# A change to a kernel

A Trainium2 kernel in raw Bass. Each change is traced through the code before it is run; then its result is given, and at the end why.

## The inputs

The reference program's inputs, by name, type and shape:

~~~text
x: float32 [1250, 512]
src: int32 [41250]
dst: int32 [41250]
L0_gnn_W1_l: float32 [512, 512]
L0_gnn_b1: float32 [512]
L0_gnn_W1_r: float32 [512, 512]
L0_gnn_W2_l: float32 [512, 512]
L0_gnn_b2: float32 [512]
L0_gnn_W2_r: float32 [512, 512]
L0_ffn_router_w1: float32 [128, 512]
L0_ffn_router_b1: float32 [128]
L0_ffn_router_w2: float32 [8, 128]
L0_ffn_router_b2: float32 [8]
L0_ffn_norm_s_w: float32 [512]
L0_ffn_norm_s_b: float32 [512]
L0_ffn_norm_t_w: float32 [512]
L0_ffn_norm_t_b: float32 [512]
L0_ffn_sp_in_w: float32 [4, 1536, 512]
L0_ffn_sp_in_b: float32 [4, 1536]
L0_ffn_sp_out_w: float32 [4, 512, 512]
L0_ffn_sp_out_b: float32 [4, 512]
L0_ffn_tq_w: float32 [4, 512, 512]
L0_ffn_tq_b: float32 [4, 512]
L0_ffn_tk_w: float32 [4, 512, 512]
L0_ffn_tk_b: float32 [4, 512]
L0_ffn_tv_w: float32 [4, 512, 512]
L0_ffn_tv_b: float32 [4, 512]
L0_ffn_tp_w: float32 [4, 512, 512]
L0_ffn_tp_b: float32 [4, 512]
L0_ffn_cross_in_w: float32 [1536, 512]
L0_ffn_cross_in_b: float32 [1536]
L0_ffn_cross_out_w: float32 [512, 512]
L0_ffn_cross_out_b: float32 [512]
L0_ffn_norm_mlp_w: float32 [512]
L0_ffn_norm_mlp_b: float32 [512]
L0_ffn_mlp_w1: float32 [2048, 512]
L0_ffn_mlp_b1: float32 [2048]
L0_ffn_mlp_w2: float32 [512, 2048]
L0_ffn_mlp_b2: float32 [512]
~~~

## The kernel

This version passes the check below. Parts that the changes do not touch are left out, as marked.

~~~python
from collections import namedtuple
from contextlib import ExitStack
import concourse.bass as bass
from concourse import mybir
F32 = mybir.dt.float32
F32R = mybir.dt.float32r
BF16 = mybir.dt.bfloat16
I32 = mybir.dt.int32
ALU = mybir.AluOpType
ACT = mybir.ActivationFunctionType
AX = mybir.AxisListType
ds = bass.ds
T, D, H, HD, NEXP = 1250, 512, 8, 64, 4
P = 125
NT = T // P
KC = D // 128
# ... lines 17 to 35 stand in the diff
UNIT = {n: 4 * i for i, n in enumerate(ORDER)}
UNIT["mlp"] = 4 * len(ORDER)
G0, S0 = 0, 16
T0 = S0 + 16 * NEXP
# ... lines 40 to 42 left out
def Sems(make, prefix, names):
    names = names.split()
    return namedtuple(prefix, names)(*[make(f"{prefix}_{n}") for n in names])
class Chain:
    def __init__(self, eng, sem, base=0):
        self.eng, self.sem, self.base, self.n = eng, sem, base, 0
    def __call__(self, ins):
        self.n += 1
        ins.then_inc(self.sem, 1)
        self.eng.wait_ge(self.sem, self.base + self.n)
class Attn:
# ... lines 54 to 57 left out
        self.cols = [P * b for b in self.blocks]
# ... lines 59 to 72 left out
        self.links = half if causal else full
# ... lines 74 to 80 left out
    def group(self, hp, g):
        return self.groups0 + 2 * HG * (hp + 1) + g + 1
def gnn_ffn_program(nc, x, src, dst, weights, qkv_bias, out_bias, row_bias, ln_cols, mlp_b1,
                    router_w1, router_w2, router_b1, router_b2, out):
    with ExitStack() as ctx:
        def sb(name, shape, dt=F32):
# ... lines 87 to 93 stand in the diff
        w_lo = sb("w_lo", [128, 4, 512], F32R)
        TB = sb("TB", [128, 3, 512])
        brow = sb("brow", [128, 512])
        ident = sb("ident", [128, 128])
        ones = sb("ones", [128, HD])
        ones_r = sb("ones_r", [128, 2], F32R)
        bcol = sb("bcol", [128, 12])
# ... lines 101 to 107 left out
        mr1 = sb("mr1", [128, NT, 2])
        rcnt = sb("rcnt", [128, NT, 1])
        cntm = sb("cntm", [128, 2])
        ngm = sb("ngm", [128, 2])
        rs = sb("rs", [128, 2, 4])
        rr = sb("rr", [128, 2])
        rt = sb("rt", [128, 48])
# ... lines 115 to 123 stand in the diff
        def rows(a):
# ... lines 125 to 135 stand in the diff
        d_i = eview(375, 375, EQ).bitcast(I32)
        s_f = eview(750, 375, EQ)
        d_f = eview(1125, 375, EQ)
        h_f = eview(1500, 375, EQ)
# ... lines 140 to 157 stand in the diff
        PB = F[:, 15120:17620].rearrange("p (b t) -> p b t", b=2)
        ACC = rows(F[:, 0:5120])
        XL = rows(F[:, 4880:10000])
        YL = V
        w1r = F[:, 15120:15632]
        w2r = F[:, 15632:15640]
        prow = F[0:1, 15700:16212]
# ... lines 165 to 167 left out
        X0 = (cols(R[:, 0:5000]), cols(R[:, 5000:10000]))
# ... lines 169 to 178 left out
        PT = [R[0:P, 5040 * p:5040 * p + 5040]
              .rearrange("p (g c s t) -> p g c s t", g=2, c=NT, s=2) for p in range(2)]
        mm_d = nc.dram_tensor("mm_d", [2, EC], F32, kind="Internal").ap()
        x1_d = nc.dram_tensor("x1_d", [NT, P, D], F32, kind="Internal").ap()
# ... lines 183 to 194 stand in the diff
        ln0, ln2, ln3 = (Sems(sem, n, ln_names) for n in ("lnx", "lnz", "lnm"))
        y_norm, y_ready = sem("y_norm"), sem("y_ready")
        x_in = [sem(f"x_in{i}") for i in range(3)]
        ln1 = Sems(sem, "h", "nrm tr ev lk")
        sp = {n: Sems(sem, "cut_" + n, names) for n, names in
              dict(x="hi lo", h="hi lo", s="val hi lo", os="hi lo", t="val hi lo st0 st1", ot="hi lo", oc="hi lo",
                   m="hi lo").items()}
        pj = {n: Sems(sem, "prod_" + n, names) for n, names in
              dict(g="ps a v", qk="a", v="ps v", u="a v t", uc="ps v", m1="a v t", m2="ps a v").items()}
# ... lines 204 to 212 stand in the diff
        row_in, row_free, xr_in, qc_st, qc_in, zt_in, x1_st, fin, out_st, biasq, pad_ok, mask_ok, ysum, zt_st, held = (
            sem(n) for n in ("row_in", "row_free", "xr_in", "qc_st", "qc_in", "zt_in", "x1_st", "fin", "out_st",
                             "biasq", "pad_ok", "mask_ok", "ysum", "zt_st", "held"))
        block = ctx.enter_context(nc.Block())
        @block.sync
        def _(eng):
            def load_units(unit, count, dram):
                for j in range(count):
                    if not isinstance(unit, int) or unit + j >= 2:
                        eng.wait_ge(w_split, 2 * (unit + j) - 2)
                    eng.dma_start(w_raw[:, j % 2, :], weights[ds(dram + j, 1), :, :].rearrange("a p c -> p (a c)")
                                  ).then_inc(w_in[j % 2], 16)
            def load_row(n, row):
                if n:
                    eng.wait_ge(row_free, n)
                eng.dma_start(brow[0:P, :], row_bias[ds(row, 1), :].to_broadcast([P, D])).then_inc(row_in, 16)
# ... lines 229 to 245 left out
            for n, (lo, hi) in enumerate(X_LOADS):
                eng.dma_start(XA[0:P, lo:hi, :], x[lo:hi, :, :].rearrange("i p f -> p i f")).then_inc(x_in[n], 16)
            eng.dma_start(lncol[:], ln_cols).then_inc(small_in, 16)
            eng.dma_start(b1col[:], mlp_b1).then_inc(small_in, 16)
            eng.dma_start(rt[:, 0:1], router_b1).then_inc(small_in, 16)
            eng.dma_start(rt[0:1, 8:16], router_b2).then_inc(small_in, 16)
            eng.wait_ge(e.mm, 2)
# ... lines 253 to 263 stand in the diff
            load_tiles(ln2, x)
            with eng.Fori(0, NT) as i:
                eng.wait_ge(ysum, i + 1)
                eng.dma_start(x1_d[ds(i, 1), :, :].rearrange("a p f -> p (a f)"),
                              RW[0:P, ds(i, 1), :].rearrange("p a f -> p (a f)")).then_inc(x1_st, 16)
# ... lines 269 to 275 left out
            eng.dma_start(bcol[:], qkv_bias[ds(e_s, 1), :, :].rearrange("a p c -> p (a c)")).then_inc(bcol_in[0], 16)
            eng.dma_start(ocol[:], out_bias[ds(e_s, 1), :, :].rearrange("a p c -> p (a c)")).then_inc(ocol_in[0], 16)
            load_row(2, e_s + ROWB["vs"])
            load_units(UNIT["qs"] + 2, 2, e_s * 16 + (S0 + 2))
            eng.dma_start(zt_d, ZT).then_inc(zt_st, 16)
# ... lines 281 to 321 left out
            eng.dma_start(XL[0:P], x1_d.rearrange("i p f -> p i f")).then_inc(ln3.src0, 16)
# ... lines 323 to 332 left out
        def _(eng):
            eng.memset(ident[:], 0.0).then_inc(const_ok, 1)
            eng.memset(ones[:], 1.0).then_inc(const_ok, 1)
            eng.memset(ones_r[:].bitcast(F32), 1.0).then_inc(const_ok, 1)
            eng.memset(eps_t[:], EPS).then_inc(const_ok, 1)
            eng.memset(zero[:], 0.0).then_inc(const_ok, 1)
# ... lines 339 to 351 stand in the diff
                if isinstance(u, int):
                    eng.wait_ge(w_in[s % 2], 16 * (u // 2 + 1))
                    if u >= 4:
                        eng.wait_ge(w_used, u - 3)
                else:
                    eng.wait_ge(w_in[s % 2], (u - s % 2) * 8 + 16)
                    eng.sem_inc(held, 1)
                    eng.wait_ge(w_used, u - 3)
                    eng.sem_inc(held, 1)
                hi_part(w_hi[:, s, :], w_raw[:, s % 2, :]).then_inc(w_split, 1)
                eng.wait_ge(w_split, 2 * u + 1)
                eng.tensor_tensor(w_lo[:, s, :], w_raw[:, s % 2, :], w_hi[:, s, :].bitcast(F32), ALU.subtract
                                  ).then_inc(w_split, 1)
            def cut_units(unit, end):
                for u in range(unit, end):
                    cut_unit(u, u % 4)
            def cut_heads(K):
                eng.sem_inc(A.scores, 2 * NT)
                with eng.Fori(0, H // 2) as hp:
                    for b in range(2):
# ... lines 372 to 380 left out
                        eng.sem_inc(held, 1)
# ... lines 382 to 386 left out
                        eng.tensor_tensor(KS[b][64:128, :], KS[b][64:128, :].bitcast(F32), KT[64:128, :].bitcast(F32),
                                          ALU.subtract).then_inc(A.cut, 1)
                        eng.wait_ge(A.cut, n0 + 5)
                        eng.wait_ge(A.pv, K.group(hp, HG * (b - 1) - 1))
                        eng.sem_inc(held, 1)
                        eng.wait_ge(pj["v"].v, NT * (K.turn + 1))
                        vh = V[0:P, :, ds(128 * hp + 64 * b, 64)]
                        eng.tensor_copy(VS[b][:, :, 0:64], vh).then_inc(A.cut, 1)
                        eng.wait_ge(A.cut, n0 + 6)
# ... lines 396 to 402 stand in the diff
            eng.wait_ge(mask_ok, 1)
            eng.affine_select(out=mask, in_=mask, compare_op=ALU.is_ge, fill=-1e30, base=0,
                              pattern=[[-1, P]], channel_multiplier=1).then_inc(mask_ok, 1)
            cut_heads(KT_)
            cut_units(UNIT["ut"], UNIT["uc"])
            cut_heads(KC_)
            cut_units(UNIT["uc"], UNIT["mlp"])
            eng.wait_ge(A.cut, 21 * H)
            eng.wait_ge(row_in, 16 * 6)
            eng.wait_ge(ln3.src0, 16)
            for i in range(NT):
# ... lines 414 to 417 left out
                eng.tensor_tensor(y, y, brow[0:P, :], ALU.add).then_inc(y_ready, 1)
            eng.wait_ge(y_ready, NT)
            eng.sem_inc(row_free, 1)
            for i in range(NT):
                tk = slice(P * i, P * i + P)
# ... lines 423 to 429 left out
        def _(eng):
            def three(to, ah, al, bh, bl, first, last):
                eng.matmul(to, ah, bh, start=first, stop=False)
                eng.matmul(to, al, bh, start=False, stop=False)
                return eng.matmul(to, ah, bl, start=False, stop=last)
            def turn(L, b, i, source=None):
# ... lines 436 to 441 left out
                ins.then_inc(L.tr, 1)
            def product_cols(J, unit, X, free, n0=0, k_ready=None, k0=0, last=None):
                for m in range(4):
                    eng.wait_ge(w_split, 2 * (unit + m) + 2)
                    if not isinstance(n0, int) or n0 + m >= 2:
                        eng.wait_ge(free, n0 + m - 1)
                    if last is not None and m < 2:
                        eng.wait_ge(last[0], last[1] - 1 + m)
                    for c, (lo, n) in enumerate(CHUNKS):
                        for k in range(KC):
                            if m == 0 and c == 0 and k_ready is not None:
                                eng.wait_ge(k_ready, k0 + k + 1)
                            wk = slice(128 * k, 128 * k + 128)
# ... lines 455 to 501 stand in the diff
                    eng.wait_ge(A.dv, i + 1)
                    to, cnt = ps[0:P, b, :], ps[0:P, 2 + b, 0:2]
                    def chunk_hi(h, c):
                        k = 5 * h + c
                        eng.matmul(to, AS[0][h][:, c, :], Y[0][0:P, k, :], start=(k == 0), stop=False)
                        ins = eng.matmul(to, AS[0][h][:, c, :], Y[1][0:P, k, :], start=False, stop=(k == NT - 1))
# ... lines 508 to 510 left out
                    for h in range(2):
                        eng.wait_ge(A.hi, 2 * i + h + 1)
                        chunk_hi(h, 0)
                        with eng.If(nlo > 0):
                            eng.wait_ge(A.lo, 2 * i + h + 1)
# ... lines 516 to 537 left out
            def scores(K, hp, n):
# ... lines 539 to 542 left out
                for c, (lo, w) in enumerate(CHUNKS):
# ... lines 544 to 549 left out
                    to = flat(n % 2)[0:P, lo:lo + w]
# ... lines 551 to 598 left out
            eng.wait_ge(const_ok, 6)
            eng.wait_ge(e.mm, 1)
            for bank, t in ((4, l_f), (5, k_f)):
                for j in range(EJ):
                    ins = eng.transpose(ps[0:P, bank, EQ * j:EQ * j + EQ], t[:, P * j:P * j + P], ident[0:EQ, 0:EQ])
# ... lines 604 to 619 stand in the diff
            eng.wait_ge(e.ev, 2)
            eng.matmul(ps[0:1, 4, :], ident[0:1, 1:2], brow[0:1, :], start=True, stop=False)
            aggregate(1, nlo)
            eng.matmul(ps[0:1, 4, :], ident[0:1, 1:2], brow[0:1, :], start=False, stop=True).then_inc(r.tr, 1)
            eng.wait_ge(r.row, 1)
            for k in range(KC):
                ins = eng.matmul(ps[:, 5, k:k + 1], prow[:, 128 * k:128 * k + 128], ones[0:1, 0:1], start=True, stop=True)
            ins.then_inc(r.tr, 1)
# ... lines 628 to 634 left out
            eng.matmul(ps[0:1, 5, 16:24], rt[:, 5:6], w2r, start=True, stop=True).then_inc(r.l, 1)
# ... lines 636 to 673 left out
        def _(eng):
# ... lines 675 to 687 left out
            def bias_cols(J, unit, dst_, bias, scale, n0=0):
                for m in range(4):
                    eng.wait_ge(w_used, unit + m + 1)
                    eng.activation(dst_[:, m, :], flat(m % 2)[:, 0:T], ACT.Identity, bias=bias[:, m:m + 1],
                                   scale=scale).then_inc(J.a, 1)
            def attend(K):
# ... lines 694 to 696 left out
                def exponentials(hp, n, between=None):
# ... lines 698 to 700 left out
                    for p, (lo, hi) in enumerate(((0, min(w, BANK)), (BANK, w))[:K.parts[n % (2 * NT)]]):
                        eng.activation(PB[0:P, n % 2, lo:hi], flat(n % 2)[0:P, lo:hi], ACT.Exp,
                                       bias=ngm[0:P, n % 2:n % 2 + 1], accum_out=rs[0:P, p, n % 4:n % 4 + 1]
# ... lines 704 to 745 left out
            def rows_hi(J, n0, first_i=0, end_i=NT):
                for i in range(first_i, end_i):
                    eng.wait_ge(J.ps, n0 + i + 1)
                    eng.activation(Y[0][0:P, i, :], ps[0:P, 6 + i % 2, :], ACT.Copy).then_inc(J.a, 1)
            def aggregate(layer):
# ... lines 751 to 764 left out
                with eng.Fori(0, NT // 2 - 1) as i2:
# ... lines 766 to 768 left out
                    stage(2 * i2 + 3)
                    finish(2 * i2 + 1, 1)
                    deviations(2 * i2 + 2, 0)
# ... lines 772 to 811 stand in the diff
            rows_hi(pj["g"], 2 * NT)
            aggregate(1)
            eng.wait_ge(r.tr, 1)
            eng.wait_ge(x1_st, 16 * NT)
            eng.activation(prow, ps[0:1, 4, :], ACT.Copy, scale=1.0 / T).then_inc(r.row, 1)
            eng.wait_ge(r.tr, 2)
            eng.activation(rt[:, 1:5], ps[:, 5, 0:4], ACT.Copy).then_inc(r.col, 1)
            eng.wait_ge(small_in, 64)
            eng.wait_ge(r.h, 1)
            eng.activation(rt[:, 5:6], ps[:, 5, 8:9], ACT.Gelu, bias=rt[:, 0:1]).then_inc(r.he, 1)
# ... lines 822 to 849 left out
            for i in range(NT + 2):
# ... lines 851 to 854 left out
                if i >= 2:
                    j = i - 2
                    eng.wait_ge(ln3.tr, j + 3)
# ... lines 858 to 860 left out
                    ins.then_inc(ln3.ev, 1)
            def mlp(q):
                for m in range(4):
                    eng.wait_ge(w_used, 8 * q + (UNIT["mlp"] + m + 1))
                    if not isinstance(q, int) or 4 * q + m >= 2:
                        eng.wait_ge(pj["m1"].t, 4 * q + m - 1)
                    b1 = b1col[:, m:m + 1] if isinstance(q, int) else b1col[:, ds(4 * q + m, 1)]
                    eng.activation(PB[:, m % 2, :], flat(m % 2)[:, 0:T], ACT.Gelu, bias=b1).then_inc(pj["m1"].a, 1)
            mlp(0)
            with eng.Fori(1, NQ) as q:
                mlp(q)
# ... lines 872 to 879 stand in the diff
            eng.tensor_copy(s_f, s_i).then_inc(e.lk, 1)
            eng.tensor_copy(d_f, d_i).then_inc(e.lk, 1)
            link.n = 2
            eng.wait_ge(e.lk, 2)
            link(eng.tensor_scalar(h_f, s_f, float(P), None, ALU.is_ge))
            for j in range(2, NT):
                link(eng.scalar_tensor_tensor(out=h_f, in0=s_f, scalar=float(P * j), in1=h_f, op0=ALU.is_ge, op1=ALU.add))
            link(eng.scalar_tensor_tensor(out=l_f, in0=h_f, scalar=float(P), in1=s_f, op0=ALU.mult, op1=ALU.subtract))
            eng.scalar_tensor_tensor(out=k_f, in0=d_f, scalar=float(NT), in1=h_f, op0=ALU.mult, op1=ALU.add
                                     ).then_inc(e.mm, 1)
            d3 = d_f.rearrange("q (j p) -> q j p", j=EJ)
            link(eng.tensor_reduce(out=mm2[:, 0:3], in_=d3, op=ALU.min, axis=AX.X))
            eng.tensor_reduce(out=mm2[:, 3:6], in_=d3, op=ALU.max, axis=AX.X).then_inc(e.mm, 1)
            def stat(L, b, source, c):
                eng.sem_inc(held, 1)
                c(eng.bn_stats(stats[0:P, b, :], source))
                eng.sem_inc(held, 1)
                eng.bn_aggr(mv[0:P, b, :], stats[0:P, b, :]).then_inc(L.var, 1)
            c = Chain(eng, ln0.lk)
            for i in range(NT + 1):
                if i < NT:
                    for n, (lo, hi) in enumerate(X_LOADS):
                        if i == lo:
                            eng.wait_ge(x_in[n], 16)
                    stat(ln0, i % 2, XA[0:P, i, :], c)
                if i:
                    b = (i - 1) % 2
                    eng.wait_ge(ln0.std, i)
# ... lines 908 to 929 stand in the diff
                    eng.tensor_tensor(X[1][:, k, :], get(k), X[0][:, k, :].bitcast(F32), ALU.subtract).then_inc(S.lo, 1)
            def cut_affine(S, w, b, X, stored=False):
                for k in range(KC):
                    if k >= 2 and stored:
                        eng.wait_ge((S.st0, S.st1)[k % 2], 16)
                    if k >= 2:
                        eng.wait_ge(S.lo, k - 1)
                    eng.tensor_scalar(PB[:, k % 2, :], ZT[:, k, :], lncol[:, w, k:k + 1], lncol[:, b, k:k + 1],
                                      ALU.mult, ALU.add).then_inc(S.val, 1)
                    if k:
                        lo_affine(S, X, k - 1)
                lo_affine(S, X, KC - 1)
            def lo_affine(S, X, k):
                eng.wait_ge(S.hi, k + 1)
                eng.tensor_tensor(X[1][:, k, :], PB[:, k % 2, :], X[0][:, k, :].bitcast(F32), ALU.subtract
# ... lines 945 to 962 stand in the diff
                A, L = ag[layer], (ln1, ln2)[layer]
                def stage_lo(i):
                    with eng.If(nlo > 0):
                        for h in range(2):
                            eng.wait_ge(A.hi, 2 * i + h + 1)
                            eng.tensor_tensor(AS[1][h], AT[0:P, 5 * h:5 * h + 5, ds(i * P, P)], AS[0][h].bitcast(F32),
                                              ALU.subtract).then_inc(A.lo, 1)
                def finish(i, b):
# ... lines 971 to 974 left out
                    if layer == 0:
                        c(eng.tensor_scalar(cntm[0:P, b:b + 1], ps[0:P, 2 + b, 0:1], 1.0, None, ALU.max))
                        c(eng.reciprocal(rc, cntm[0:P, b:b + 1]))
                        eng.wait_ge(L.tr, i + 1)
# ... lines 979 to 992 left out
                    eng.tensor_copy(m1[:, 1:2], sd[0:P, b, 1:2]).then_inc(L.lk, 1)
                    eng.tensor_scalar(TB[0:P, b, :], rw, mv[0:P, b, 0:1], sd[0:P, b, 1:2],
                                      ALU.subtract, ALU.mult).then_inc(ysum, 1)
# ... lines 996 to 1000 left out
                    eng.wait_ge(L.tr, i + 2)
                    eng.tensor_scalar(TB[0:P, 2, :], TB[0:P, b, :], mv[0:P, b, 0:1], sd[0:P, b, 1:2],
                                      ALU.subtract, ALU.mult).then_inc(L.nrm, 1)
                stage_lo(0)
                with eng.Fori(0, NT // 2 - 1) as i2:
                    for b in range(2):
                        stage_lo(2 * i2 + b + 1)
                        finish(2 * i2 + b, b)
# ... lines 1009 to 1045 stand in the diff
            rows_lo(pj["g"], NT)
            rows_bias(pj["g"], RW, 3 * NT, 2)
            aggregate(1, nlo)
            eng.wait_ge(r.l, 1)
            link = Chain(eng, r.lk)
            link(eng.tensor_tensor(rt[0:1, 24:32], ps[0:1, 5, 16:24], rt[0:1, 8:16], ALU.add))
            for j in range(2):
# ... lines 1053 to 1057 left out
                eng.tensor_scalar(idx_i[0:1, j:j + 1], rt[0:1, 33:34], -1.0, 4.0, ALU.mult, ALU.add).then_inc(r.i, 1)
            def scaled_bias(n, came):
                eng.wait_ge(came, 16)
                eng.tensor_scalar(bcol_q[:], bcol[:, 0:4], SCALE, None, ALU.mult).then_inc(biasq, 1)
            def attend(K):
# ... lines 1063 to 1071 left out
                def greatest(c, n):
# ... lines 1073 to 1077 left out
                    eng.tensor_reduce(out=ngm[0:P, n % 2:n % 2 + 1], in_=flat(n % 2)[0:P, 0:K.cols[i]], op=ALU.max,
                                      axis=AX.X, negate=True).then_inc(A.negmax, 1)
# ... lines 1080 to 1169 left out
            J = pj["uc"]
# ... lines 1171 to 1186 left out
            def lo_tile(i):
                tk = slice(P * i, P * i + P)
# ... lines 1189 to 1234 left out
def kernel(**inputs):
# ... lines 1236 to 1259 left out
    row_bias = [a["L0_gnn_b1"], a["L0_gnn_b2"]] + [f["sp_in_b"][n][2 * D:] for n in range(NEXP)]
# ... lines 1261 to 1287 left out
~~~

## The check

Each version is built for the chip and then run in the instruction-level simulator with its race detector on. The run must end, and the outputs must be finite and agree with the reference within bounds. A version can fail by a data race, a semaphore race, a deadlock, NaN or inf, wrong values, a read of memory that it has not written, or a refusal by the build. The simulator fills memory that was never written with NaN and refuses most reads of bytes that still belong to an earlier tile.

## Change 1, to the kernel above

~~~diff
--- before.py
+++ after.py
@@ -17,19 +17,20 @@
 E = 41250
 EC = E // P
 EQ, EJ = 110, 3
-WD = 25
-NW = T // WD
+EG = 4
+NG = -(-EC // EG)
+EP = EG * NG
+WD = 20
 WK = WD * NT
+TA = T + WD
+LAG = 2
 EPS = 1e-5
 SCALE = float(HD) ** -0.5
 BANK = 512
 CHUNKS = [(0, 512), (512, 512), (1024, 226)]
-EG = 4
-EP = -(-EC // EG) * EG
 EA = 2
-RING = 2
+RING = 4
 X_LOADS = [(0, 2), (2, 5), (5, NT)]
-SEG = 5
 HG = NT // 2
 NQ = 4
 ORDER = ["g1l", "g1r", "g2l", "g2r", "qs", "ks", "vs", "us", "qc", "qt", "kt", "vt", "ut", "kc", "vc", "uc"]
@@ -87,7 +88,7 @@
             return ctx.enter_context(nc.sbuf_tensor(name, shape, dt))
         def sem(name):
             return ctx.enter_context(nc.semaphore(name))
-        F = sb("F", [128, 22620])
+        F = sb("F", [128, 22820])
         R = sb("R", [128, 22740], F32R)
         w_raw = sb("w_raw", [128, 2, 512])
         w_hi = sb("w_hi", [128, 4, 512], F32R)
@@ -115,9 +116,7 @@
         eps_t = sb("eps_t", [128, 1])
         zero = sb("zero", [128, 1])
         idx_i = sb("idx_i", [1, 2], I32)
-        win = sb("win", [1, NW], I32)
-        wide = sb("wide", [1, NW + 1])
-        many = sb("many", [1, 1], I32)
+        flags = sb("flags", [1, 2], I32)
         ps = ctx.enter_context(nc.psum_tensor("ps", [128, 8, BANK], F32))
         def flat(a):
             return ps[:, 3 * a:3 * a + 3, :].rearrange("p a b -> p (a b)")
@@ -125,11 +124,11 @@
             return a.rearrange("p (i f) -> p i f", i=NT)
         def cols(a):
             return a.rearrange("p (k t) -> p k t", k=KC)
-        AT = F[:, 0:12500].rearrange("p (h d) -> p h d", h=NT)
-        RW = rows(F[:, 12500:17620])
-        ZT = cols(F[:, 17620:22620])
+        AT = F[:, 0:NT * TA].rearrange("p (h d) -> p h d", h=NT)
+        RW = rows(F[:, 12700:17820])
+        ZT = cols(F[:, 17820:22820])
         XA = rows(F[:, 0:5120])
-        e_base = 12500
+        e_base = 12700
         def eview(off, n, parts=P):
             return F[0:parts, e_base + off:e_base + off + n]
         s_i = eview(0, 375, EQ).bitcast(I32)
@@ -140,18 +139,25 @@
         l_f = eview(0, 375, EQ)
         k_f = eview(375, 375, EQ)
         mm2 = eview(1875, 6, EQ)
-        loT = eview(1882, EP)
-        keyT = eview(2214, EP)
-        wcol = eview(2546, 8, NW)
-        woff = eview(2554, NW)
-        iota_b = eview(2604, 128).bitcast(BF16)
-        zero_b = eview(2732, 125).bitcast(BF16)
-        oh_key = eview(2858, RING * EG * 125).bitcast(BF16).rearrange("p (r g c) -> p r g c", r=RING, g=EG)
-        oh_lo = eview(3858, RING * EG * 64).bitcast(BF16).rearrange("p (r g c) -> p r g c", r=RING, g=EG)
-        dbc = eview(2858, 2 * EC, NW)
-        msk = eview(3518, EC, NW)
-        cid = eview(4370, EP, NW)
-        sq_lo = eview(4370, RING * EG * 64).bitcast(BF16).rearrange("p (r g c) -> p r g c", r=RING, g=EG)
+        dbc = eview(1882, 2 * EP, P).rearrange("p (m c) -> p m c", m=2)
+        tb = TB[:, :, :].rearrange("p a b -> p (a b)")
+        loT = tb[0:P, 0:EP]
+        keyT = tb[0:P, EP:2 * EP]
+        iota_b = tb[0:P, 2 * EP:2 * EP + 100].bitcast(BF16)
+        lowest = tb[0:P, 764:764 + NG]
+        highest = tb[0:P, 848:848 + NG]
+        ten = tb[0:P, 932:932 + NG]
+        first_d = tb[0:1, 1016:1016 + NG].bitcast(I32)
+        spans = tb[0:1, 1100:1100 + NG]
+        above = tb[0:1, 1184:1184 + NG - 8]
+        top = tb[0:1, 1268:1270]
+        z_base = 17820
+        def zview(off, r, g, c):
+            return (F[0:P, z_base + off:z_base + off + r * g * c // 2].bitcast(BF16)
+                    .rearrange("p (r g c) -> p r g c", r=r, g=g))
+        oh_key = zview(0, RING, EG, WK)
+        oh_lo = zview(RING * EG * WK // 2, RING, EG, 128)
+        sq_lo = zview(RING * EG * (WK + 128) // 2, 2, EA, 128)
         QK = F[:, 0:10000].rearrange("p (j m t) -> p j m t", j=2, m=KC)
         V = rows(F[:, 10000:15120])
         XR = cols(F[:, 10000:15000])
@@ -183,12 +189,9 @@
         zt_d = nc.dram_tensor("zt_d", [128, KC, T], F32, kind="Internal").ap()
         xt_d = nc.dram_tensor("xt_d", [128, KC, T], F32, kind="Internal").ap()
         qc_d = nc.dram_tensor("qc_d", [128, KC, T], F32, kind="Internal").ap()
-        def groups_of(eng, w):
-            both = eng.value_load(win[0:1, ds(w, 1)], min_val=1, max_val=128 * (EP // EG - 1) + EP // EG)
-            why = "VectorE packs group numbers below EP / EG into both"
-            first = nc.s_assert_within(eng.snap(both >> 7), 0, EP // EG - 1, skip_runtime_bounds_check_because=why)
-            end = nc.s_assert_within(eng.snap(both & 127), 1, EP // EG, skip_runtime_bounds_check_because=why)
-            return first, end
+        def passes(eng):
+            widest = eng.value_load(flags[0:1, 1:2], min_val=0, max_val=T - 1)
+            return eng.snap((widest * 205) >> 12)
         const_ok, small_in, w_split, w_used = (sem(n) for n in ("const_ok", "small_in", "w_split", "w_used"))
         w_in = [sem("w_in0"), sem("w_in1")]
         ln_names = "src0 src1 var std nrm tr ev lk"
@@ -204,9 +207,11 @@
         A = Sems(sem, "att", "qin0 qin1 cut scores negmax exp tr hi lo pv diag bc bot post lk")
         KS_, KT_, KC_ = Attn(0, False), Attn(1, True), Attn(2, False)
         ag = [Sems(sem, f"agg{n}", "hi lo pe cnt dv") for n in range(2)]
-        e = Sems(sem, "edge", "in_ lk tr mm mmd mmi w win ev many")
-        key_ready, lo_sq, lo_ready, oh_used, at_ready, at_free = (
-            sem(n) for n in ("key_ready", "lo_sq", "lo_ready", "oh_used", "at_ready", "at_free"))
+        e = Sems(sem, "edge", "in_ lk tr mm mmd mmi base flags ev")
+        key_ready, lo_sq, lo_ready, oh_used, at_zero, at_added = (
+            sem(n) for n in ("key_ready", "lo_sq", "lo_ready", "oh_used", "at_zero", "at_added"))
+        far = Sems(sem, "far", "lk ready used added")
+        at_done = sem("at_done")
         r = Sems(sem, "router", "in_ sums row tr col h he l i lk")
         bcol_in = [sem(f"bcol_in{i}") for i in range(4)]
         ocol_in = [sem(f"ocol_in{i}") for i in range(2)]
@@ -253,11 +258,8 @@
             eng.dma_start(mm_d.rearrange("m (q j) -> q m j", j=EJ), mm2.rearrange("q (m j) -> q m j", m=2)
                           ).then_inc(e.mmd, 16)
             eng.wait_ge(e.mmd, 16)
-            eng.dma_start(dbc, mm_d.rearrange("m c -> (m c)").unsqueeze(0).to_broadcast([NW, 2 * EC])
-                          ).then_inc(e.mmi, 16)
-            eng.wait_ge(e.w, 2)
-            eng.dma_start(win[:, :].unsqueeze(2), wcol[:, 7:8].bitcast(I32)).then_inc(e.win, 16)
-            eng.dma_start(wide[:, 0:NW].unsqueeze(2), wcol[:, 6:7]).then_inc(e.win, 16)
+            for m in range(2):
+                eng.dma_start(dbc[:, m, 0:EC], mm_d[m:m + 1, :].to_broadcast([P, EC])).then_inc(e.mmi, 16)
             load_row(0, ROWB["g1"])
             load_units(0, 16, G0)
             load_row(1, ROWB["g2"])
@@ -339,13 +341,14 @@
             eng.wait_ge(const_ok, 1)
             eng.affine_select(out=ident[:], in_=ident[:], compare_op=ALU.not_equal, fill=1.0, base=0,
                               pattern=[[-1, 128]], channel_multiplier=1).then_inc(const_ok, 1)
-            for t, step, count, per_partition in ((iota_b[:, 0:250], 1, 250, 0), (woff, WK, NW, 0), (cid, 1, EP // EG, 0),
-                                                  (wcol[:, 0:1], 1, 1, WD), (rt[0:1, 16:20], -1, 4, 0)):
-                eng.iota(t, pattern=[[step, count]] + ([[0, EG]] if t is cid else []), base=4 if step < 0 else 0, channel_multiplier=per_partition,
+            for t, step, count in ((iota_b, 1, WK), (rt[0:1, 16:20], -1, 4)):
+                eng.iota(t, pattern=[[step, count]], base=4 if step < 0 else 0, channel_multiplier=0,
                          allow_small_or_imprecise_dtypes=True).then_inc(const_ok, 1)
-            eng.memset(zero_b, 0.0).then_inc(const_ok, 1)
             eng.memset(loT[:, EC:EP], 0.0).then_inc(const_ok, 1)
             eng.memset(keyT[:, EC:EP], -1.0).then_inc(const_ok, 1)
+            eng.memset(dbc[:, 0, EC:EP], float(T)).then_inc(const_ok, 1)
+            eng.memset(dbc[:, 1, EC:EP], -1.0).then_inc(const_ok, 1)
+            eng.memset(F[0:P, 5120:NT * TA], 0.0).then_inc(at_zero, 1)
             def hi_part(to, a):
                 return eng.tensor_tensor(to, a, zero[0:to.shape[0], :].to_broadcast(list(to.shape)), ALU.add)
             def cut_unit(u, s):
@@ -396,7 +399,11 @@
                         eng.sem_inc(held, 1)
                         eng.tensor_tensor(VS[b][:, :, 64:128], vh, VS[b][:, :, 0:64].bitcast(F32), ALU.subtract
                                           ).then_inc(A.cut, 1)
-            cut_units(0, UNIT["us"])
+            eng.wait_ge(const_ok, 12)
+            cut_units(0, 4)
+            eng.wait_ge(ln0.tr, NT + 2)
+            eng.memset(F[0:P, 0:5120], 0.0).then_inc(at_zero, 1)
+            cut_units(4, UNIT["us"])
             cut_heads(KS_)
             cut_units(UNIT["us"], UNIT["ut"])
             eng.memset(mask, 0.0).then_inc(mask_ok, 1)
@@ -455,47 +462,51 @@
                             ins = three(flat(m % 2)[:, lo:lo + n], w_hi[:, m, wk], w_lo[:, m, wk],
                                         X[0][:, k, lo:lo + n], X[1][:, k, lo:lo + n], k == 0, k == KC - 1)
                     ins.then_inc(w_used, 1)
-            def product_tile(J, i, unit, X, free, n0=0, ready=None, k0=0):
-                if not isinstance(n0, int) or n0 + i >= 2:
+            def product_part(J, i, k, unit, X, free, n0=0, ready=None, k0=0):
+                if k == 0 and (not isinstance(n0, int) or n0 + i >= 2):
                     eng.wait_ge(free, n0 + i - 1)
                 tk = slice(P * i, P * i + P)
+                if i == 0:
+                    eng.wait_ge(w_split, 2 * (unit + k) + 2)
+                    if ready is not None:
+                        eng.wait_ge(ready, k0 + k + 1)
+                ins = three(ps[0:P, 6 + i % 2, :], X[0][:, k, tk], X[1][:, k, tk],
+                            w_hi[:, k, :], w_lo[:, k, :], k == 0, k == KC - 1)
+                if i == NT - 1 and k < KC - 1:
+                    ins.then_inc(w_used, 1)
+                if k == KC - 1:
+                    ins.then_inc(J.ps, 1)
+                    if i == NT - 1:
+                        eng.wait_ge(J.ps, n0 + NT)
+                        eng.sem_inc(w_used, 1)
+            def product_tile(J, i, unit, X, free, n0=0, ready=None, k0=0):
                 for k in range(KC):
-                    if i == 0:
-                        eng.wait_ge(w_split, 2 * (unit + k) + 2)
-                        if ready is not None:
-                            eng.wait_ge(ready, k0 + k + 1)
-                    ins = three(ps[0:P, 6 + i % 2, :], X[0][:, k, tk], X[1][:, k, tk],
-                                w_hi[:, k, :], w_lo[:, k, :], k == 0, k == KC - 1)
-                    if i == NT - 1 and k < KC - 1:
-                        ins.then_inc(w_used, 1)
-                ins.then_inc(J.ps, 1)
-                if i == NT - 1:
-                    eng.wait_ge(J.ps, n0 + NT)
-                    eng.sem_inc(w_used, 1)
+                    product_part(J, i, k, unit, X, free, n0, ready, k0)
             def product_rows(J, unit, X, free, n0=0, ready=None):
                 for i in range(NT):
                     product_tile(J, i, unit, X, free, n0, ready)
-            pair = eng.alloc_register("pair")
-            def adjacency(first_w2, end_w2):
-                with eng.Fori(first_w2, end_w2) as w2:
-                    for j in range(2):
-                        w = 2 * w2 + j
-                        acc = ps[:, j, 0:WK]
-                        first, end = groups_of(eng, w)
-                        eng.wait_ge(at_free, w + 1)
-                        eng.matmul(acc, zero_b[:, 0:128], zero_b[:, 0:WK], start=True, stop=False)
-                        with eng.Fori(first, end):
-                            now = eng.snap(pair)
-                            slot = eng.snap(now & (RING - 1))
-                            eng.wait_ge(lo_ready, now + 1)
-                            eng.wait_ge(key_ready, now + 1)
-                            for g in range(EG):
-                                ins = eng.matmul(acc, oh_lo[:, ds(slot, 1), g, :].rearrange("p a c -> p (a c)"),
-                                                 oh_key[:, ds(slot, 1), g, :].rearrange("p a c -> p (a c)"),
-                                                 start=False, stop=False)
-                            ins.then_inc(oh_used, 1)
-                            eng.reg_add(pair, pair, 1)
-                        eng.matmul(acc, zero_b[:, 0:128], zero_b[:, 0:WK], start=False, stop=True).then_inc(at_ready, 1)
+            def group(g):
+                eng.wait_ge(lo_ready, g + 1)
+                eng.wait_ge(key_ready, g + 1)
+                if g >= 4:
+                    eng.wait_ge(at_added, g - 3)
+                for c in range(EG):
+                    ins = eng.matmul(ps[:, g % 4, 0:WK], oh_lo[:, g % RING, c, :], oh_key[:, g % RING, c, :],
+                                     start=(c == 0), stop=(c == EG - 1))
+                ins.then_inc(oh_used, 1)
+            def far_groups(extra):
+                done = eng.alloc_register("far_done")
+                eng.reg_mov(done, 0)
+                with eng.If(extra > 0):
+                    with eng.Fori(0, extra):
+                        with eng.Fori(0, NG):
+                            now = eng.snap(done)
+                            eng.wait_ge(far.ready, now + 1)
+                            for c in range(EG):
+                                ins = eng.matmul(ps[:, 0, 0:WK], oh_lo[:, 0, c, :], oh_key[:, 0, c, :],
+                                                 start=(c == 0), stop=(c == EG - 1))
+                            ins.then_inc(far.used, 1)
+                            eng.reg_add(done, done, 1)
             def aggregate(layer, nlo):
                 L, A = (ln1, ln2)[layer], ag[layer]
                 def sums(i, b):
@@ -604,16 +615,16 @@
             ins.then_inc(e.tr, 1)
             for i in range(NT):
                 turn(ln0, i % 2, i, XA[0:P, i, :])
-            eng.wait_ge(const_ok, 14)
-            eng.wait_ge(e.win, 32)
-            eng.reg_mov(pair, 0)
-            for seg in range(SEG):
-                adjacency(NW // 2 // SEG * seg, NW // 2 // SEG * (seg + 1))
-                for i in range(NT // SEG * seg, NT // SEG * (seg + 1)):
-                    product_tile(pj["g"], i, UNIT["g1l"], X0, pj["g"].v, ready=sp["x"].lo)
-            product_rows(pj["g"], UNIT["g1r"], X0, pj["g"].v, n0=NT)
-            eng.wait_ge(e.many, 1)
-            nlo = eng.value_load(many[0:1, 0:1], min_val=0, max_val=1)
+            for g in range(NG):
+                group(g)
+                i, k = g // KC, g % KC
+                if i < NT:
+                    product_part(pj["g"], i, k, UNIT["g1l"], X0, pj["g"].v, ready=sp["x"].lo)
+                elif i < 2 * NT:
+                    product_part(pj["g"], i - NT, k, UNIT["g1r"], X0, pj["g"].v, n0=NT)
+            eng.wait_ge(e.flags, 2)
+            nlo = eng.value_load(flags[0:1, 0:1], min_val=0, max_val=1)
+            far_groups(passes(eng))
             aggregate(0, nlo)
             product_rows(pj["g"], UNIT["g2l"], X0, pj["g"].v, n0=2 * NT, ready=sp["h"].lo)
             product_rows(pj["g"], UNIT["g2r"], X0, pj["g"].v, n0=3 * NT)
@@ -772,40 +783,32 @@
                 finish(NT - 2, 0)
                 deviations(NT - 1, 1)
                 finish(NT - 1, 1)
-            pair = eng.alloc_register("pair")
-            eng.reg_mov(pair, 0)
-            def one_hots(w):
-                first, end = groups_of(eng, w)
-                with eng.Fori(first, end) as c:
-                    now = eng.snap(pair)
-                    slot = eng.snap(now & (RING - 1))
-                    eng.wait_ge(oh_used, now + 1)
-                    for g in range(EA):
-                        ins = eng.activation(sq_lo[:, ds(slot, 1), g, :].rearrange("p a c -> p (a c)"),
-                                             iota_b[:, 0:128], ACT.Square, bias=loT[:, ds(c * EG + g, 1)])
-                    ins.then_inc(lo_sq, 1)
-                    eng.wait_ge(lo_sq, now + 1)
-                    eng.activation(oh_lo[:, ds(slot, 1), 0:EA, :].rearrange("p a g c -> p (a g c)"),
-                                   sq_lo[:, ds(slot, 1), 0:EA, :].rearrange("p a g c -> p (a g c)"), ACT.Relu,
-                                   bias=ones[0:P, 0:1], scale=-1.0).then_inc(lo_ready, 1)
-                    eng.reg_add(pair, pair, 1)
-            def window_out(w, j):
-                eng.wait_ge(at_ready, w + 1)
-                eng.activation(AT[0:P, :, ds(w * WD, WD)],
-                               ps[0:P, j, 0:WK].rearrange("p (d h) -> p h d", h=NT), ACT.Copy).then_inc(at_free, 1)
-            eng.wait_ge(e.win, 32)
-            one_hots(0)
-            for seg in range(SEG):
-                w0, pairs = NW // SEG * seg, NW // SEG // 2 - (seg == SEG - 1)
-                with eng.Fori(0, pairs) as w2:
-                    for j in range(2):
-                        one_hots(2 * w2 + (w0 + j + 1))
-                        window_out(2 * w2 + (w0 + j), j)
-                if seg == SEG - 1:
-                    one_hots(NW - 1)
-                    window_out(NW - 2, 0)
-                    window_out(NW - 1, 1)
-                rows_hi(pj["g"], 0, NT // SEG * seg, NT // SEG * (seg + 1))
+            def squares(g):
+                if g >= 2:
+                    eng.wait_ge(lo_ready, g - 1)
+                for c in range(EA):
+                    ins = eng.activation(sq_lo[:, g % 2, c, :], iota_b[:, 0:128], ACT.Square,
+                                         bias=loT[:, EG * g + c:EG * g + c + 1])
+                ins.then_inc(lo_sq, 1)
+            def one_hots(g):
+                eng.wait_ge(lo_sq, g + 1)
+                if g >= RING:
+                    eng.wait_ge(oh_used, g - RING + 1)
+                eng.activation(oh_lo[:, g % RING, 0:EA, :].rearrange("p g c -> p (g c)"),
+                               sq_lo[:, g % 2, :, :].rearrange("p g c -> p (g c)"), ACT.Relu,
+                               bias=ones[0:P, 0:1], scale=-1.0).then_inc(lo_ready, 1)
+            eng.wait_ge(const_ok, 12)
+            eng.wait_ge(sp["x"].lo, KC)
+            squares(0)
+            for g in range(NG):
+                if g + 1 < NG:
+                    squares(g + 1)
+                one_hots(g)
+                i = (g - KC - 1) // KC
+                if g % KC == 1 and 0 <= i < NT:
+                    rows_hi(pj["g"], 0, i, i + 1)
+            eng.wait_ge(at_added, NG)
+            eng.wait_ge(at_done, 1)
             aggregate(0)
             eng.wait_ge(ln1.ev, NT + 2)
             cut_hi(sp["h"], lambda k: ZT[:, k, :], X0, False)
@@ -872,8 +875,7 @@
         @block.vector
         def _(eng):
             for s, n in ((ln0.tr, 2), (ln0.ev, 2), (ln1.tr, 2), (ln1.ev, 2), (ln2.tr, 2), (ln2.ev, 2), (ln3.tr, 2),
-                         (ln3.ev, 2), (at_free, 2), (ag[0].pe, 2), (ag[0].dv, 2), (ag[1].pe, 2), (ag[1].dv, 2),
-                         (oh_used, RING)):
+                         (ln3.ev, 2), (ag[0].pe, 2), (ag[0].dv, 2), (ag[1].pe, 2), (ag[1].dv, 2)):
                 eng.sem_inc(s, n)
             link = Chain(eng, e.lk)
             eng.wait_ge(e.in_, 32)
@@ -908,22 +910,22 @@
                     c(eng.reciprocal(sd[0:P, b, 1:2], sd[0:P, b, 0:1]))
                     eng.tensor_scalar(XA[0:P, i - 1, :], XA[0:P, i - 1, :], mv[0:P, b, 0:1], sd[0:P, b, 1:2],
                                       ALU.subtract, ALU.mult).then_inc(ln0.nrm, 1)
-            eng.wait_ge(const_ok, 14)
-            eng.wait_ge(e.mmi, 16)
-            link(eng.tensor_scalar(wcol[:, 1:2], wcol[:, 0:1], float(WD - 1), None, ALU.add))
-            link(eng.tensor_scalar(msk, dbc[:, EC:2 * EC], wcol[:, 0:1], None, ALU.is_ge))
-            link(eng.scalar_tensor_tensor(out=msk, in0=dbc[:, 0:EC], scalar=wcol[:, 1:2], in1=msk,
-                                          op0=ALU.is_le, op1=ALU.mult))
-            link(eng.scalar_tensor_tensor(out=dbc[:, 0:EC], in0=cid[:, 0:EC], scalar=1.0, in1=msk, op0=ALU.add, op1=ALU.mult))
-            link(eng.tensor_reduce(out=wcol[:, 2:3], in_=dbc[:, 0:EC], op=ALU.max, axis=AX.X))
-            link(eng.scalar_tensor_tensor(out=dbc[:, 0:EC], in0=msk, scalar=-1000.0, in1=cid[:, 0:EC], op0=ALU.mult, op1=ALU.add))
-            link(eng.tensor_reduce(out=wcol[:, 4:5], in_=dbc[:, 0:EC], op=ALU.min, axis=AX.X))
-            link(eng.tensor_scalar(wcol[:, 3:4], wcol[:, 2:3], 1.0, None, ALU.max))
-            link(eng.tensor_scalar(wcol[:, 5:6], wcol[:, 3:4], -1.0, None, ALU.add))
-            link(eng.tensor_scalar(wcol[:, 1:2], wcol[:, 4:5], 1000.0, wcol[:, 5:6], ALU.add, ALU.min))
-            eng.tensor_tensor(wcol[:, 6:7], wcol[:, 3:4], wcol[:, 1:2], ALU.subtract).then_inc(e.w, 1)
-            eng.scalar_tensor_tensor(out=wcol[:, 7:8].bitcast(I32), in0=wcol[:, 1:2], scalar=128.0, in1=wcol[:, 3:4],
-                                     op0=ALU.mult, op1=ALU.add).then_inc(e.w, 1)
+            eng.wait_ge(const_ok, 12)
+            eng.wait_ge(e.mmi, 32)
+            eng.wait_ge(e.ev, 2)
+            four = dbc.rearrange("p m (g c) -> p m g c", c=EG)
+            link(eng.tensor_reduce(out=lowest, in_=four[:, 0, :, :], op=ALU.min, axis=AX.X))
+            link(eng.tensor_reduce(out=highest, in_=four[:, 1, :, :], op=ALU.max, axis=AX.X))
+            link(eng.tensor_scalar(ten, lowest, float(NT), None, ALU.mult))
+            key4 = keyT.rearrange("p (g c) -> p g c", c=EG)
+            link(eng.tensor_tensor(key4, key4, ten.unsqueeze(2).to_broadcast([P, NG, EG]), ALU.subtract))
+            eng.tensor_scalar(first_d, lowest[0:1, :], 1.0, None, ALU.mult).then_inc(e.base, 1)
+            link(eng.tensor_tensor(spans, highest[0:1, :], lowest[0:1, :], ALU.subtract))
+            link(eng.tensor_reduce(out=top[:, 1:2], in_=spans, op=ALU.max, axis=AX.X))
+            link(eng.tensor_tensor(above, highest[0:1, 0:NG - 8], lowest[0:1, 8:NG], ALU.is_ge))
+            link(eng.tensor_reduce(out=top[:, 0:1], in_=above, op=ALU.max, axis=AX.X))
+            eng.tensor_scalar(flags[:, 0:1], top[:, 0:1], 1.0, None, ALU.mult).then_inc(e.flags, 1)
+            eng.tensor_scalar(flags[:, 1:2], top[:, 1:2], 1.0, None, ALU.mult).then_inc(e.flags, 1)
             def cut_lo(S, get, X):
                 for k in range(KC):
                     eng.wait_ge(S.hi, k + 1)
@@ -945,18 +947,18 @@
                                   ).then_inc(S.lo, 1)
             eng.wait_ge(ln0.ev, NT + 2)
             cut_lo(sp["x"], lambda k: ZT[:, k, :], X0)
-            eng.wait_ge(e.win, 32)
-            eng.wait_ge(e.ev, 2)
             def rows_lo(J, a0, first_i=0, end_i=NT):
                 for i in range(first_i, end_i):
                     eng.wait_ge(J.a, a0 + i + 1)
                     eng.tensor_tensor(Y[1][0:P, i, :], ps[0:P, 6 + i % 2, :], Y[0][0:P, i, :].bitcast(F32), ALU.subtract
                                       ).then_inc(J.v, 1)
+            def row_bias(J, dst_, n0, i):
+                eng.wait_ge(J.ps, n0 + i + 1)
+                eng.tensor_tensor(dst_[0:P, i, :], ps[0:P, 6 + i % 2, :], brow[0:P, :], ALU.add).then_inc(J.v, 1)
             def rows_bias(J, dst_, n0, row):
                 eng.wait_ge(row_in, 16 * row)
                 for i in range(NT):
-                    eng.wait_ge(J.ps, n0 + i + 1)
-                    eng.tensor_tensor(dst_[0:P, i, :], ps[0:P, 6 + i % 2, :], brow[0:P, :], ALU.add).then_inc(J.v, 1)
+                    row_bias(J, dst_, n0, i)
                 eng.wait_ge(J.v, n0 + NT)
                 eng.sem_inc(row_free, 1)
             def aggregate(layer, nlo):
@@ -1009,37 +1011,75 @@
                 stage_lo(NT - 1)
                 finish(NT - 2, 0)
                 finish(NT - 1, 1)
-            eng.wait_ge(e.win, 32)
-            link(eng.tensor_reduce(out=wide[:, NW:NW + 1], in_=wide[:, 0:NW], op=ALU.max, axis=AX.X))
-            eng.tensor_scalar(many[:, :], wide[:, NW:NW + 1], float(4096 // (P * EG)), None, ALU.is_gt
-                              ).then_inc(e.many, 1)
-            eng.wait_ge(e.many, 1)
-            nlo = eng.value_load(many[0:1, 0:1], min_val=0, max_val=1)
-            pair = eng.alloc_register("pair")
-            eng.reg_mov(pair, 0)
-            for seg in range(SEG):
-                with eng.Fori(NW // SEG * seg, NW // SEG * (seg + 1)) as w:
-                    first, end = groups_of(eng, w)
-                    with eng.Fori(first, end) as c:
-                        now = eng.snap(pair)
-                        slot = eng.snap(now & (RING - 1))
-                        eng.wait_ge(oh_used, now + 1)
-                        eng.scalar_tensor_tensor(out=oh_lo[:, ds(slot, 1), EA:EG, :].rearrange("p a g c -> p (a g) c"),
-                                                 in0=iota_b[:, 0:128].unsqueeze(1).to_broadcast([P, EG - EA, 128]),
-                                                 scalar=-1.0,
-                                                 in1=loT[:, ds(c * EG + EA, EG - EA)].unsqueeze(2)
-                                                 .to_broadcast([P, EG - EA, 128]),
-                                                 op0=ALU.mult, op1=ALU.is_equal)
-                        eng.scalar_tensor_tensor(out=oh_key[:, ds(slot, 1), :, :].rearrange("p a g c -> p (a g) c"),
-                                                 in0=iota_b[:, 0:WK].unsqueeze(1).to_broadcast([P, EG, WK]),
-                                                 scalar=woff[:, ds(w, 1)],
-                                                 in1=keyT[:, ds(c * EG, EG)].unsqueeze(2).to_broadcast([P, EG, WK]),
-                                                 op0=ALU.add, op1=ALU.is_equal).then_inc(key_ready, 1)
-                        eng.reg_add(pair, pair, 1)
-                if seg:
-                    rows_lo(pj["g"], 0, NT // SEG * (seg - 1), NT // SEG * seg)
-            rows_lo(pj["g"], 0, NT - NT // SEG, NT)
-            rows_bias(pj["g"], RW, NT, 1)
+            def one_hots(g):
+                if g >= RING:
+                    eng.wait_ge(oh_used, g - RING + 1)
+                for c in range(EA, EG):
+                    eng.tensor_scalar(oh_lo[:, g % RING, c, :], iota_b[:, 0:128], loT[:, EG * g + c:EG * g + c + 1], 0.0,
+                                      ALU.add, ALU.is_equal)
+                for c in range(EG):
+                    ins = eng.tensor_scalar(oh_key[:, g % RING, c, :], iota_b, keyT[:, EG * g + c:EG * g + c + 1], None,
+                                            ALU.is_equal)
+                ins.then_inc(key_ready, 1)
+            def add_group(g):
+                d0 = eng.value_load(first_d[0:1, g:g + 1], min_val=0, max_val=T - 1)
+                eng.wait_ge(oh_used, g + 1)
+                if g:
+                    eng.wait_ge(at_added, g)
+                to = AT[0:P, :, ds(d0, WD)]
+                eng.tensor_tensor(to, ps[0:P, g % 4, 0:WK].rearrange("p (d h) -> p h d", h=NT), to, ALU.add
+                                  ).then_inc(at_added, 1)
+            def far_groups(extra):
+                links, done = eng.alloc_register("far_links"), eng.alloc_register("far_adds")
+                eng.reg_mov(links, 0)
+                eng.reg_mov(done, 0)
+                with eng.If(extra > 0):
+                    with eng.Fori(0, extra):
+                        n = eng.snap(links)
+                        eng.tensor_scalar(keyT, keyT, float(WK), None, ALU.subtract).then_inc(far.lk, 1)
+                        eng.wait_ge(far.lk, n + 1)
+                        eng.tensor_scalar(lowest, lowest, float(WD), float(T), ALU.add, ALU.min).then_inc(far.lk, 1)
+                        eng.wait_ge(far.lk, n + 2)
+                        eng.tensor_scalar(first_d, lowest[0:1, :], 1.0, None, ALU.mult).then_inc(far.lk, 1)
+                        eng.wait_ge(far.lk, n + 3)
+                        eng.reg_add(links, links, 3)
+                        with eng.Fori(0, NG) as g:
+                            now = eng.snap(done)
+                            d0 = eng.value_load(first_d[0:1, ds(g, 1)], min_val=0, max_val=T)
+                            for c in range(EG):
+                                eng.tensor_scalar(oh_lo[:, 0, c, :], iota_b[:, 0:128], loT[:, ds(g * EG + c, 1)], 0.0,
+                                                  ALU.add, ALU.is_equal)
+                                ins = eng.tensor_scalar(oh_key[:, 0, c, :], iota_b, keyT[:, ds(g * EG + c, 1)], None,
+                                                        ALU.is_equal)
+                            ins.then_inc(far.ready, 1)
+                            eng.wait_ge(far.used, now + 1)
+                            to = AT[0:P, :, ds(d0, WD)]
+                            eng.tensor_tensor(to, ps[0:P, 0, 0:WK].rearrange("p (d h) -> p h d", h=NT), to, ALU.add
+                                              ).then_inc(far.added, 1)
+                            eng.wait_ge(far.added, now + 1)
+                            eng.reg_add(done, done, 1)
+                eng.sem_inc(at_done, 1)
+            eng.wait_ge(e.base, 1)
+            eng.wait_ge(sp["x"].lo, KC)
+            eng.wait_ge(at_zero, 2)
+            for g in range(NG + LAG):
+                if g < NG:
+                    one_hots(g)
+                if g >= LAG:
+                    add_group(g - LAG)
+                i = (g - KC - 1) // KC
+                if g % KC == 2 and 0 <= i < NT:
+                    rows_lo(pj["g"], 0, i, i + 1)
+                elif g % KC == 2 and NT <= i < 2 * NT:
+                    if i == NT:
+                        eng.wait_ge(row_in, 16)
+                    row_bias(pj["g"], RW, NT, i - NT)
+            eng.wait_ge(pj["g"].v, 2 * NT)
+            eng.sem_inc(row_free, 1)
+            eng.wait_ge(at_added, NG)
+            eng.wait_ge(e.flags, 2)
+            nlo = eng.value_load(flags[0:1, 0:1], min_val=0, max_val=1)
+            far_groups(passes(eng))
             aggregate(0, nlo)
             eng.wait_ge(ln1.ev, NT + 2)
             cut_lo(sp["h"], lambda k: ZT[:, k, :], X0)
~~~

### Trace

1. The diff in order.
- Constants: NG=83, EP=332, WD=20, WK=200, TA=1270, RING=4, LAG=2.
- F grows to 22820; win, wide, many go, flags [1,2] comes.
- AT is F 0:12700, RW 12700:17820, ZT 17820:22820. loT, keyT, iota_b and statistics move to TB; one-hots move into ZT's bytes.
- `groups_of` becomes `passes`; semaphores at_zero, at_added, at_done, far.* and e.base, e.flags appear.
- Sync loads dbc by two DMAs. GpSimd writes the constants, zeroes AT and cuts units in two pieces.
- TensorE issues 83 unrolled groups on banks 0..3 with product parts on 6..7, then far groups.
- ScalarE issues squares and one-hots. VectorE computes bases and flags, one-hots, and adds into AT.

2. Space. Large tensors: F 91280, R 90960, w_raw 4096, w_hi 8192, w_lo 8192, TB 6144, brow 2048, ident 512, ones 256: 211680 bytes. Printed small ones (ones_r 8, bcol 48, mr1 80, rcnt 40, cntm 8, ngm 8, rs 32, rr 8, rt 192, eps_t, zero, idx_i, flags 24) add 448: 212128. The limit by the Trainium skill's SBUF page is about 208 KiB. The tensors of lines 101 to 107 are not printed; they may take about 700 bytes. Net growth is 800 - 408 + 8 = 400 bytes. lncol, b1col, stats and the like are small columns, so this stays a modest risk.

3. TB layout. loT 0:332, keyT 332:664, iota_b 664:764 (200 bf16), lowest 764:847, highest 848:931, ten 932:1015, first_d 1016:1099, spans 1100:1183, above 1184:1259, top 1268:1270, all inside 1536. ZT-based views: 1600 + 1024 + 256 = 2880 words, inside 5000. dbc sits at F 14582:15246, past mm2 (1875:1881) and h_f.

4. Constants. Count on const_ok: five memsets, affine_select, two iotas, four pad memsets = 12. Waits for 12 stand on GpSimd, ScalarE and VectorE. Old count: 6+5+3=14, which agrees. Columns 330,331 hold keyT -1 and dbc T / -1, so they match no key in 0..199 and affect no min or max. bf16 holds 0..199 exactly.

5. Who writes loT and keyT before squares reads them? ScalarE does `eng.wait_ge(sp["x"].lo, KC)`, but VectorE's `eng.wait_ge(e.ev, 2)` precedes its cut_lo, so e.ev is behind that semaphore. Closed.

6. Can one-hots overwrite a live ZT? Both writers wait sp["x"].lo at 4. Each lo subtract waits S.hi, so both reads of ZT ended. At the other end ScalarE waits `at_added, NG` and `at_done, 1` before aggregate(0), which rewrites ZT through ln1; TensorE's reads are before oh_used and far.used. No overlap in time.

7. Zeroing AT. The first memset covers 5120:12700, disjoint from XA (0:5120) and from e_base 12700. The second waits ln0.tr NT+2: seed 2 plus ten turns, so all XA reads by TensorE are over. VectorE waits at_zero 2 before its first add. GpSimd issued cut_units(0,4) before that, needing only w_in; sync reaches those loads after e.mm from VectorE. No cycle.

8. Statistics. Sync gives e.mmi 32, VectorE waits 32. Every dependent VectorE instruction uses `link`, which waits. first_d is followed by the e.base wait and flags by e.flags 2. keyT minus 10*lowest gives 10*(d-lowest)+h, matching "p (d h)". Loads lie in 0..1249, and ds(1249,20) ends at 1269 within 1270.

9. Banks and slots in group. g=0..3: banks 0..3 with no at_added wait; g=4 waits at_added 1, the add of group 0 from bank 0. g=82 waits 79, the add of group 78, bank 2. Slot reuse: g=4 waits oh_used 1; g=82 waits 79. The removed seed of RING matches the new form g-RING+1. Could group 0 hit an unevacuated turn or edge transpose? It needs lo_ready 1, behind sp["x"].lo, hence ln0.ev. Closed.

10. ScalarE squares: sq_lo slot g%2 is rewritten after lo_ready g-1, the Relu of g-2. Trip 0: squares(0), squares(1), one_hots(0) waits lo_sq 1. Last trip: one_hots(82) waits lo_sq 83. loT is -lo, so 1-(iota-lo)^2 clipped is a one-hot; VectorE compares iota+loT with 0. Same meaning.

11. Interleave. TensorE finishes product i at g=4i+3. ScalarE's rows_hi(i) comes at g=4i+5, after one_hots(4i+5), for g=5..41. VectorE's rows_lo(i) comes at g=4i+6: 6..42. row_bias at g=46..82, i=10..19, all ten. Does product j deadlock? At g=4j it waits v at j-1, given at VectorE trip 4j-2, which needs add_group(4j-4), so oh_used 4j-3; TensorE passed group 4j-4 already. Last: product part 9 of g1r ends at g=79, row_bias at 82 reads it, before add_group(83). No cycle.

12. Weights. g1r at g=40 waits w_split 10, GpSimd's unit 4, which waits w_used 1 from product 9 at g=36; the fourth w_used follows J.ps 10. GpSimd's extra wait on ln0.tr ended long before.

13. add_group: oh_used g+1, then at_added g before overlapping read-modify-write of AT. One PSUM and one SBUF input are legal by the Trainium skill's PSUM page. RW rows overwrite dbc and edge views only after e.ev, e.mmi and the linked reductions.

14. Far path. widest 19: 3895>>12=0; 20: 4100>>12=1; 1249 gives 62. Each pass shifts keyT by 200 and base by 20, capped at T, where ds ends exactly at 1270. TensorE waits far.ready, VectorE far.used then far.added, bank 0 after at_added NG. Both engines take the same count. With sorted edges of about 33 per node, 500 edges span about 16 nodes, so zero passes are likely.

15. flags[0]: a cell above 4096 needs nine groups of 500, so highest[g] >= lowest[g+8]; the `above` width 75 fits. Ordering for TensorE and VectorE is e.flags 2. Aggregate on TensorE starts with A.hi from ScalarE, which waited at_added.

16. VectorE unrolls 83 `value_load` calls. Whether registers are returned is not printed; this is a build risk only.

17. Forecast: no fault follows from the printed lines. The riskiest access is the one-hot ring over ZT, closed by `eng.wait_ge(sp["x"].lo, KC)` and by `at_added, NG`. Remaining doubts are space and registers at the build.

Verdict before the run: it passes the check (chance of passing: 77 in 100).

### Result

The version passed the check. It also gave the right result on a Trainium2 chip.

## Why change 1 passed

A near version failed with a data race:

~~~text
RaceCondition: Single-core race (core 0)
WRITE(F) without proper synchronization with prior op READ(F) which is DVE instruction #68, but this WRITE is only synchronized with DVE instructions through #64.
Prior Instruction I-15892 : DVE TensorTensor wait:S[cut_x_hi]>=2 out=[dt.float32r@R_set+6250:[[22740, 128], [1, 1250]]] in=[dt.float32@F_set+19070:[[22820, 128], [1, 1250]], dt.float32@R_set+1250:[[22740, 128], [1, 1250]]] op=AluOpType.subtract  update:S[cut_x_lo]++1
[cut]
~~~

From that version to this one:

~~~diff
--- before.py
+++ after.py
@@ -1061,4 +1061,5 @@
                 eng.sem_inc(at_done, 1)
             eng.wait_ge(e.base, 1)
+            eng.wait_ge(sp["x"].lo, KC)
             eng.wait_ge(at_zero, 2)
             for g in range(NG + LAG):
~~~

The place where this change could most easily break is the new placement of the one-hots in ZT's bytes. ZT starts at 17820, and cut_lo for k=1 reads 19070 to 20320. `oh_lo` starts at 19420, so VectorE's first trip writes slot 0, c=2 and c=3, at 19548 to 19676, inside that range. On this engine `eng.wait_ge(sp["x"].lo, KC)` before the loop makes all four cut subtracts complete first.

The near version differs only by that line. Its message names the unprotected read: a DVE subtract from `F_set+19070`, waiting `cut_x_hi` at 2 and incrementing `cut_x_lo`, which is k=1. The message does not print the writer. It is likely VectorE's own `oh_lo` write in trip 0, because ScalarE's writers already stand behind their own `eng.wait_ge(sp["x"].lo, KC)`. The other waits before trip 0's writes, `e.base` and `at_zero`, do not cover read #68, and trip 0 has no `oh_used` wait; the message says the write is ordered only through #64.

The rule comes from the message: issue order on VectorE does not count as ordering a write after an earlier read. At the other end, `at_added, NG` and `at_done, 1` hold ScalarE back from its aggregate, and so from the reuse of ZT.

The trace in hindsight. The forecast was right. Step 6 decided it, and step 17 named the wait that the near version lacks.

Step 2 holds: with `NW` at 50, the removed `win`, `wide` and `many` are 200 + 204 + 4 = 408 bytes, so net growth is 400, and its total of 212128 stands.

Step 11 is false in "before add_group(83)". NG is 83, so the last is add_group(82); row_bias at trip 82 follows add_group(80) and precedes add_group(81).

The pass settles the space doubt of step 2 and the register doubt of step 16, both of which rested on left-out lines. Step 14's claim that zero far passes are likely rests on a guess that edges are sorted; the result does not show whether the far path ran.

To carry over. When a scratch buffer is moved into bytes that the same VectorE queue has just read, check for a semaphore wait covering the last of those reads, on each engine that writes the new buffer.
